# A change to a kernel

A Trainium2 kernel in Tile. Each change is traced through the code before it is run; then its result is given, and at the end why.

## The inputs

From the reference program:

~~~python
kernel_name = 'mk_macaron_d2_jaxref_r8_d034b1'
~~~

The reference program's inputs, by name, type and shape:

~~~text
L0_attn_x: float32 [8, 256, 128]
L0_attn_Wqkv: float32 [384, 128]
L0_attn_Wproj: float32 [128, 128]
L0_attn_bproj: float32 [128]
L0_ffn_norm_g: float32 [128]
L0_ffn_norm_b: float32 [128]
L0_ffn_slot_g: float32 [128]
L0_ffn_slot_b: float32 [128]
L0_ffn_scale: float32 [1]
L0_ffn_slot_embeds: float32 [16, 64, 128]
L0_ffn_Wg: float32 [16, 128, 256]
L0_ffn_bg: float32 [16, 256]
L0_ffn_Wu: float32 [16, 128, 256]
L0_ffn_bu: float32 [16, 256]
L0_ffn_Wd: float32 [16, 256, 128]
L0_ffn_bd: float32 [16, 128]
L1_attn_Wq: float32 [128, 128]
L1_attn_Wk: float32 [128, 128]
L1_attn_Wv: float32 [128, 128]
L1_attn_Wo: float32 [128, 128]
L1_attn_bo: float32 [128]
L1_attn_proj: float32 [16, 32, 8]
L1_ffn_w1_w: float32 [512, 128]
L1_ffn_w1_s: float32 [512]
L1_ffn_w2_w: float32 [512, 128]
L1_ffn_w2_s: float32 [512]
L1_ffn_h1_w: float32 [512, 512]
L1_ffn_h1_s: float32 [512]
L1_ffn_h2_w: float32 [512, 512]
L1_ffn_h2_s: float32 [512]
L1_ffn_w3_w: float32 [128, 512]
L1_ffn_w3_s: float32 [128]
~~~

## The kernel

This version passes the check below. Lines that stand in the diff are not repeated here, as marked.

~~~python
from contextlib import ExitStack
import concourse.bass as bass
import concourse.tile as tile
from concourse import mybir
from concourse.bass import ts
from concourse.masks import make_identity
from concourse._compat import with_exitstack
F32 = mybir.dt.float32
AF = mybir.ActivationFunctionType
ALU = mybir.AluOpType
AX = mybir.AxisListType
P = 128
@with_exitstack
# ... lines 14 to 49 stand in the diff
        if turn[0] % 2:
            nc.vector.tensor_copy(dst, src)
        else:
            nc.scalar.copy(dst, src)
    def load(name, shape, src=None, eng=nc.sync):
# ... lines 55 to 85 stand in the diff
    w1 = load("w1T", [P, NH])
    w2w = load("w2T", [P, NH])
    s1 = load("s1", [P, NO])
# ... lines 89 to 97 stand in the diff
    wv = load("WvT", [P, D])
    wo = load("WoT", [P, D])
    bo = load("bo", [P, D], i["bo"].partition_broadcast(P))
    proj = load("projT", [P, M])
    ident = const.tile([P, P], F32, tag="ident", name="ident")
    make_identity(nc, ident)
    def block_mask(n, value, name):
        w = P // n
        t = const.tile([P, n], F32, tag=name, name=name)
        nc.gpsimd.memset(t, value)
        nc.gpsimd.affine_select(
            out=t, in_=t, compare_op=ALU.is_ge, fill=0.0, base=0,
            pattern=[[-w, n]], channel_multiplier=1,
        )
        nc.gpsimd.affine_select(
            out=t, in_=t, compare_op=ALU.is_ge, fill=0.0, base=w - 1,
            pattern=[[w, n]], channel_multiplier=-1,
        )
        return t
    m16 = block_mask(H, 1.0, "m16")
# ... lines 118 to 164 stand in the diff
        proj.unsqueeze(1).to_broadcast([P, H, M]),
# ... lines 166 to 175 stand in the diff
            got = front(n)
            if before is not None:
# ... lines 178 to 521 stand in the diff
    from concourse.bass_utils import run_bass_kernel_spmd
    def get(name):
        return np.asarray(inputs[name])
    def columns(a):
# ... lines 526 to 540 stand in the diff
        **{k + "T": get("L1_attn_" + k).T for k in ("Wq", "Wk", "Wv", "Wo")},
        "bo": get("L1_attn_bo"),
        "projT": get("L1_attn_proj").transpose(0, 2, 1).reshape(P, -1),
        **{k + "T": get(f"L1_ffn_{k}_w").T for k in ("w1", "w2", "h1", "h2", "w3")},
        "s1": columns(get("L1_ffn_w1_s")),
        "s2": columns(get("L1_ffn_w2_s")),
        "hs1": columns(get("L1_ffn_h1_s")),
        "hs2": columns(get("L1_ffn_h2_s")),
        "s3": get("L1_ffn_w3_s"),
    }
    nc = bacc.Bacc("TRN2", target_bir_lowering=False, num_devices=1)
    arrays, aps = {}, {}
    for name, a in laid.items():
        a = np.ascontiguousarray(a)
        arrays[f"in_{name}"] = a
        aps[name] = nc.dram_tensor(
            f"in_{name}", a.shape, mybir.dt.from_np(a.dtype), kind="ExternalInput"
        ).ap()
    out = nc.dram_tensor("out_0", (8, 256, 128), F32, kind="ExternalOutput").ap()
    with tile.TileContext(nc) as tc:
        macaron_kernel(tc, aps, out)
    return run_bass_kernel_spmd(nc, [arrays], core_ids=[0]).results[0]["out_0"]
~~~

## The check

Each version is built for the chip and then run in the instruction-level simulator with its race detector on. The run must end, and the outputs must be finite and agree with the reference within bounds. A version can fail by a data race, a semaphore race, a deadlock, NaN or inf, wrong values, a read of memory that it has not written, or a refusal by the build. The simulator fills memory that was never written with NaN and refuses most reads of bytes that still belong to an earlier tile. Tile gives a tile its slot at its first write; tiles of one tag take their slots in the order in which the code first writes them, while other ready work may be reordered; a deadlock over slots is found when the kernel is built.

## Change 1, to the kernel above

~~~diff
--- before.py
+++ after.py
@@ -14,36 +14,36 @@
 def macaron_kernel(ctx: ExitStack, tc: tile.TileContext, i: dict, out: bass.AP):
     nc = tc.nc
     B, N, D = out.shape
-    G, BG = 2, 4
     TT = N // P
-    NT = BG * TT
+    NT = B * TT
     E, S, F = 16, 64, 256
     NS = E * S
     NJ = NS // P
     H, DK, M = 16, 8, 32
     NH = 512
     NO = NH // P
+    S1 = S + 1
+    NB = B // 2
     const = ctx.enter_context(tc.tile_pool(name="const", bufs=1))
-    xp = ctx.enter_context(tc.tile_pool(name="xp", bufs=1))
-    yp = ctx.enter_context(tc.tile_pool(name="yp", bufs=2))
-    ytp = ctx.enter_context(tc.tile_pool(name="ytp", bufs=3))
+    yp = ctx.enter_context(tc.tile_pool(name="yp", bufs=8))
+    ytp = ctx.enter_context(tc.tile_pool(name="ytp", bufs=4))
     b16 = ctx.enter_context(tc.tile_pool(name="b16", bufs=1))
-    b8 = ctx.enter_context(tc.tile_pool(name="b8", bufs=4))
-    w4 = ctx.enter_context(tc.tile_pool(name="w4", bufs=7))
-    w2 = ctx.enter_context(tc.tile_pool(name="w2", bufs=4))
+    b8 = ctx.enter_context(tc.tile_pool(name="b8", bufs=8))
+    w4 = ctx.enter_context(tc.tile_pool(name="w4", bufs=6))
+    wep = ctx.enter_context(tc.tile_pool(name="wep", bufs=4))
     sm = ctx.enter_context(tc.tile_pool(name="sm", bufs=4))
     psa = ctx.enter_context(tc.tile_pool(name="psa", bufs=3, space=bass.MemoryType.PSUM))
     psb = ctx.enter_context(tc.tile_pool(name="psb", bufs=2, space=bass.MemoryType.PSUM))
-    def pa(shape):
-        return psa.tile(shape, F32, tag="a", name="pa")
-    def pb(shape):
-        return psb.tile(shape, F32, tag="b", name="pb")
-    def t4(shape):
-        return w4.tile(shape, F32, tag="w4", name="t4")
-    def t2(shape):
-        return w2.tile(shape, F32, tag="w2", name="t2")
-    def t8(shape):
-        return b8.tile(shape, F32, tag="b8", name="t8")
+    def pa(shape, name="pa"):
+        return psa.tile(shape, F32, tag="a", name=name)
+    def pb(shape, name="pb"):
+        return psb.tile(shape, F32, tag="b", name=name)
+    def t4(shape, name="t4"):
+        return w4.tile(shape, F32, tag="w4", name=name)
+    def t8(shape, name="t8"):
+        return b8.tile(shape, F32, tag="b8", name=name)
+    def small(shape, name, bufs=None):
+        return sm.tile(shape, F32, tag=name, name=name, bufs=bufs)
     turn = [0]
     def evacuate(dst, src):
         turn[0] += 1
@@ -55,31 +55,23 @@
         t = const.tile(shape, F32, tag=name, name=name)
         eng.dma_start(t, i[name] if src is None else src)
         return t
-    xs = [xp.tile([P, NT, D], F32, tag=f"x{g}", name=f"x{g}") for g in range(G)]
+    x = const.tile([P, NT, D], F32, tag="x", name="x")
     xin = i["L0_attn_x"].rearrange("b (p t) d -> p b t d", t=TT)
     xout = out.rearrange("b (p t) d -> p b t d", t=TT)
-    def x_of(g):
-        return xs[g].rearrange("p (b t) d -> p b t d", t=TT)
-    nc.sync.dma_start(x_of(0), xin[:, 0:BG])
-    se_raw = t4([P, NJ, D])
+    def x_of(b, n=1):
+        return x[:, b * TT : (b + n) * TT, :].rearrange("p (b t) d -> p b t d", t=TT)
+    for q in range(4):
+        nc.sync.dma_start(x_of(2 * q, 2), xin[:, 2 * q : 2 * q + 2])
+    se_raw = t4([P, NJ, D], "se_raw")
     nc.scalar.dma_start(se_raw, i["slot_embeds"].rearrange("(j p) d -> p j d", p=P))
-    ng = load("norm_g", [P, 1])
-    nb = load("norm_b", [P, 1])
-    sg = load("slot_g", [P, 1])
-    sb = load("slot_b", [P, 1])
-    sc = load("scale", [P, 1], i["scale"].partition_broadcast(P))
-    nc.sync.dma_start(x_of(1), xin[:, BG : 2 * BG])
-    wg = const.tile([P, E, F], F32, tag="wg", name="wg")
-    wu = const.tile([P, E, F], F32, tag="wu", name="wu")
-    wd = const.tile([P, E, 2, D], F32, tag="wd", name="wd")
-    bg = load("bg", [P, E, 2], eng=nc.scalar)
-    bu = load("bu", [P, E, 2], eng=nc.scalar)
-    bd = load("bd", [P, E], eng=nc.scalar)
-    for q in range(4):
-        e4 = slice(4 * q, 4 * q + 4)
-        nc.sync.dma_start(wg[:, e4, :], i["Wg"][e4].rearrange("e d f -> d e f"))
-        nc.gpsimd.dma_start(wu[:, e4, :], i["Wu"][e4].rearrange("e d f -> d e f"))
-        nc.sync.dma_start(wd[:, e4], i["Wd"][e4].rearrange("e (c p) o -> p e c o", p=P))
+    sg = load("slot_g", [P, 1], eng=nc.scalar)
+    sb = load("slot_b", [P, 1], eng=nc.scalar)
+    sc = load("scale", [P, 1], i["scale"].partition_broadcast(P), eng=nc.scalar)
+    ng = load("norm_g", [P, 1], eng=nc.scalar)
+    nb = load("norm_b", [P, 1], eng=nc.scalar)
+    bg = load("bg", [P, E, 2], eng=nc.gpsimd)
+    bu = load("bu", [P, E, 2], eng=nc.gpsimd)
+    bd = load("bd", [P, E, D], i["bd"].partition_broadcast(P), eng=nc.gpsimd)
     wqkv = load("WqkvT", [P, 3 * D])
     wproj = load("WprojT", [P, D])
     bproj = load("bproj", [P, D], i["bproj"].partition_broadcast(P))
@@ -89,9 +81,7 @@
     s2 = load("s2", [P, NO])
     hs1 = load("hs1", [P, NO])
     hs2 = load("hs2", [P, NO])
-    h1w = load("h1T", [P, NO, NH], i["h1T"].rearrange("(k p) o -> p k o", p=P))
-    h2w = load("h2T", [P, NO, NH], i["h2T"].rearrange("(k p) o -> p k o", p=P))
-    w3 = load("w3T", [P, NO, D], i["w3T"].rearrange("(k p) o -> p k o", p=P))
+    w3s = load("w3T", [P, NO, D], i["w3T"].rearrange("(k p) o -> p k o", p=P))
     s3 = load("s3", [P, D], i["s3"].partition_broadcast(P))
     wq = load("WqT", [P, D])
     wk = load("WkT", [P, D])
@@ -118,47 +108,52 @@
     half16 = block_mask(H, 0.5, "half16")
     m4 = block_mask(4, 1.0, "m4")
     EPS = 1e-5
-    eps = const.tile([P, 1], F32, tag="eps", name="eps")
-    nc.gpsimd.memset(eps, EPS)
-    eps2 = const.tile([P, 1], F32, tag="eps2", name="eps2")
-    nc.gpsimd.memset(eps2, EPS * EPS)
-    def normalize(y, x, twice):
-        mv = sm.tile([P, NT, 2], F32, tag="mv", name="mv")
-        for t in range(NT):
-            st = sm.tile([P, 6], F32, tag="st", name="st")
+    power = const.tile([P, NJ], F32, tag="power", name="power")
+    nc.gpsimd.memset(power, -0.5)
+    def normalize(y, x, n, twice):
+        mv = small([P, n, 2], "mv")
+        for t in range(n):
+            st = small([P, 6], "st")
             nc.vector.bn_stats(st, x[:, t, :])
             nc.vector.bn_aggr(mv[:, t, :], st)
-        sd = sm.tile([P, NT], F32, tag="sd", name="sd")
-        if twice:
-            nc.scalar.activation(sd, mv[:, :, 1], AF.Sqrt, bias=eps2, scale=1.0 + EPS)
-        else:
-            nc.scalar.activation(sd, mv[:, :, 1], AF.Sqrt, bias=eps, scale=1.0)
-        rs = sm.tile([P, NT], F32, tag="rs", name="rs")
-        nc.vector.reciprocal(rs, sd)
-        for t in range(NT):
-            nc.vector.tensor_scalar(
+        rs = small([P, n], "rs")
+        nc.gpsimd.tensor_scalar(
+            rs, mv[:, :, 1], 1.0 + EPS if twice else 1.0, EPS * EPS if twice else EPS,
+            ALU.mult, ALU.add,
+        )
+        nc.gpsimd.tensor_tensor(rs, rs, power[:, 0:n], ALU.pow)
+        for t in range(n):
+            nc.gpsimd.tensor_scalar(
                 y[:, t, :], x[:, t, :], mv[:, t, 0:1], rs[:, t : t + 1], ALU.subtract, ALU.mult
             )
-    def transposed(y, half, finish):
-        pt = pb([P, 4, P])
-        for t in range(4):
-            nc.tensor.transpose(pt[:, t, :], y[:, 4 * half + t, :], ident)
-        yt = ytp.tile([P, 512], F32, tag="yt", name="yt")
+    def norm(tiles, twice):
+        n = len(tiles)
+        y = yp.tile([P, n, D], F32, tag="y", name="y")
+        normalize(y, x[:, tiles[0] : tiles[0] + n, :], n, twice)
+        return y
+    def transposed(y, n, finish):
+        pt = pb([P, n, P], "pty")
+        for t in range(n):
+            nc.tensor.transpose(pt[:, t, :], y[:, t, :], ident)
+        yt = ytp.tile([P, n * P], F32, tag="yt", name="yt")
         finish(yt, pt.rearrange("p t c -> p (t c)"))
         return yt
     gs = const.tile([P, 1], F32, tag="gs", name="gs")
     bs = const.tile([P, 1], F32, tag="bs", name="bs")
     nc.vector.tensor_mul(gs, sg, sc)
     nc.vector.tensor_mul(bs, sb, sc)
-    se_n = t4([P, NJ, D])
-    normalize(se_n, se_raw, False)
-    seT = const.tile([P, NS], F32, tag="seT", name="seT")
-    pse = pa([P, NJ, P])
+    se_n = t4([P, NJ, D], "se_n")
+    normalize(se_n, se_raw, NJ, False)
+    seT = [const.tile([P, NJ, 2, S], F32, tag=f"seT{k}", name=f"seT{k}") for k in range(2)]
+    pse = pa([P, NJ, P], "pse")
     for j in range(NJ):
         nc.tensor.transpose(pse[:, j, :], se_n[:, j, :], ident)
     nc.vector.tensor_scalar(
-        seT, pse.rearrange("p j c -> p (j c)"), gs, bs, ALU.mult, ALU.add
+        seT[0].rearrange("p j k s -> p (j k s)"), pse.rearrange("p j c -> p (j c)"),
+        gs, bs, ALU.mult, ALU.add,
     )
+    for k in range(2):
+        nc.gpsimd.tensor_copy(seT[1][:, :, k, :], seT[0][:, :, 1 - k, :])
     pbd = const.tile([P, H, M], F32, tag="pbd", name="pbd")
     nc.gpsimd.tensor_tensor(
         pbd,
@@ -166,10 +161,8 @@
         m16.unsqueeze(2).to_broadcast([P, H, M]),
         ALU.mult,
     )
-    s3h = const.tile([P, D], F32, tag="s3h", name="s3h")
-    nc.gpsimd.tensor_scalar(s3h, s3, 0.5, None, ALU.mult)
-    w3s = const.tile([P, NO, D], F32, tag="w3s", name="w3s")
-    nc.gpsimd.tensor_tensor(w3s, w3, s3h.unsqueeze(1).to_broadcast([P, NO, D]), ALU.mult)
+    nc.gpsimd.tensor_scalar(s3, s3, 0.5, None, ALU.mult)
+    nc.gpsimd.tensor_tensor(w3s, w3s, s3.unsqueeze(1).to_broadcast([P, NO, D]), ALU.mult)
     def pipelined(items, front, back):
         before = None
         for n in items:
@@ -178,344 +171,361 @@
                 back(*before)
             before = (n, got)
         back(*before)
-    def moe(g, y):
-        x = xs[g]
+    def dispatch(b, y, slots):
         def affine(dst, src):
             nc.vector.tensor_scalar(dst, src, ng, nb, ALU.mult, ALU.add)
-        yt = [transposed(y, half, affine) for half in range(2)]
-        slots = b16.tile([P, NJ, BG, 2, S], F32, tag="slots", name="slots")
-        comb = [t8([P, NJ, N]) for _ in range(BG)]
-        rsum = sm.tile([P, NT], F32, tag="rsum", name="rsum", bufs=2)
-        ssum = sm.tile([P, NT], F32, tag="ssum", name="ssum", bufs=2)
-        def keys(b):
-            return yt[b // 2][:, (b % 2) * N : (b % 2 + 1) * N]
-        def combine_front(b, t):
-            pl = pa([P, NS])
-            for h in range(2):
-                nc.tensor.matmul(
-                    pl[:, ts(h, 512)], keys(b)[:, ts(t, P)], seT[:, ts(h, 512)],
-                    start=True, stop=True,
-                )
-            mx = sm.tile([P, 1], F32, tag="mx", name="mx")
+        yt = transposed(y, TT, affine)
+        se = seT[b % 2].rearrange("p j k s -> p j (k s)")
+        comb = t8([P, NJ, N], "comb")
+        for h in range(2):
+            pl = pa([P, 4, N], "pl")
+            for j in range(4):
+                nc.tensor.matmul(pl[:, j, :], se[:, 4 * h + j, :], yt, start=True, stop=True)
+            raw = comb[:, 4 * h : 4 * h + 4, :]
+            nc.scalar.copy(raw, pl)
+            mx = small([P, 4], "mx")
             nc.vector.tensor_reduce(mx, pl, AX.X, ALU.max, negate=True)
-            ex = t4([P, NS])
-            n = b * TT + t
-            nc.scalar.activation(ex, pl, AF.Exp, bias=mx, accum_out=ssum[:, n : n + 1])
-            return ex
-        def combine_back(b, t, ex):
-            pt = pa([P, NJ, P])
-            for j in range(NJ):
-                nc.tensor.transpose(pt[:, j, :], ex[:, ts(j, P)], ident)
-            for h in range(2):
-                evacuate(comb[b][:, ts(h, 4), ts(t, P)], pt[:, ts(h, 4), :])
-        def dispatch_front(b, h):
-            pl = pa([P, 4, N])
-            for j in range(4):
-                nc.tensor.matmul(
-                    pl[:, j, :], seT[:, ts(4 * h + j, P)], keys(b), start=True, stop=True
-                )
-            mx = sm.tile([P, 4], F32, tag="mx4", name="mx4")
-            nc.vector.tensor_reduce(mx, pl, AX.X, ALU.max, negate=True)
-            ex = t4([P, 4, N])
-            su = sm.tile([P, 4], F32, tag="su4", name="su4")
+            ex = t4([P, 4, N], "ex")
+            su = small([P, 4], "su")
             for j in range(4):
                 nc.scalar.activation(
-                    ex[:, j, :], pl[:, j, :], AF.Exp,
+                    ex[:, j, :], raw[:, j, :], AF.Exp,
                     bias=mx[:, j : j + 1], accum_out=su[:, j : j + 1],
                 )
-            rs = sm.tile([P, 4], F32, tag="rs4", name="rs4")
+            rs = small([P, 4], "rsu")
             nc.vector.reciprocal(rs, su)
             nc.gpsimd.tensor_tensor(ex, ex, rs.unsqueeze(2).to_broadcast([P, 4, N]), ALU.mult)
-            return ex
-        def dispatch_back(b, h, ex):
-            pt = pa([P, TT, 4, P])
+            pt = pa([P, TT, 4, P], "pt")
+            dm = t4([P, TT, 4 * P], "dm")
             for t in range(TT):
                 for j in range(4):
                     nc.tensor.transpose(pt[:, t, j, :], ex[:, j, ts(t, P)], ident)
-            dm = t4([P, TT, 4 * P])
+                evacuate(dm[:, t, :], pt[:, t].rearrange("p j c -> p (j c)"))
+            po = pb([P, 4, 2, S], "pos")
             for t in range(TT):
-                evacuate(dm[:, t, :], pt[:, t].rearrange("p j c -> p (j c)"))
-            po = pb([P, 4, P])
-            for t in range(TT):
-                nc.tensor.matmul(
-                    po.rearrange("p j s -> p (j s)"), y[:, b * TT + t, :], dm[:, t, :],
+                nc.tensor.matmul(
+                    po.rearrange("p j k s -> p (j k s)"), y[:, t, :], dm[:, t, :],
                     start=(t == 0), stop=(t == TT - 1),
                 )
+            blocks = slice(1, 3) if b % 2 else slice(0, 4, 3)
             nc.vector.tensor_scalar(
-                slots[:, 4 * h : 4 * h + 4, b].rearrange("p j k s -> p j (k s)"), po, ng, nb,
-                ALU.mult, ALU.add,
-            )
-        steps = []
-        for b in range(BG):
-            for k in range(2):
-                steps += [(dispatch_front, dispatch_back, b, k), (combine_front, combine_back, b, k)]
-        pipelined(steps, lambda s: s[0](*s[2:]), lambda s, ex: s[1](*s[2:], ex))
-        nc.vector.reciprocal(rsum, ssum)
-        nc.vector.tensor_scalar_mul(rsum, rsum, 0.5)
-        def expert_front(e):
-            pe = pa([P, 2, 2, BG * S])
-            rhs = slots[:, e // 2, :, e % 2, :]
-            for k, w in enumerate((wg, wu)):
+                slots[:, 4 * h : 4 * h + 4, b // 2, blocks, 0:S], po, ng, nb, ALU.mult, ALU.add
+            )
+        pm = small([P, N], "pm", bufs=2)
+        nc.vector.tensor_reduce(pm, comb.rearrange("p j n -> p n j"), AX.X, ALU.max)
+        pt = pb([P, TT, P], "ptm")
+        for t in range(TT):
+            nc.tensor.transpose(pt[:, t, :], pm[:, ts(t, P)], ident)
+        mn = small([P, TT], "mn")
+        nc.vector.tensor_reduce(mn, pt, AX.X, ALU.max)
+        pbc = pb([P, N], "pbc")
+        for t in range(TT):
+            nc.tensor.matmul(
+                pbc[:, ts(t, P)], mn[:, t : t + 1].to_broadcast([P, P]), ident,
+                start=True, stop=True,
+            )
+        mb = small([P, N], "mb", bufs=2)
+        nc.scalar.copy(mb, pbc)
+        for h in range(2):
+            raw = comb[:, 4 * h : 4 * h + 4, :]
+            nc.gpsimd.tensor_tensor(
+                raw, raw, mb.unsqueeze(1).to_broadcast([P, 4, N]), ALU.subtract
+            )
+            nc.scalar.activation(raw, raw, AF.Exp)
+        return comb
+    def experts(slots):
+        eo = slots.rearrange("p j a k s -> p j (a k s)").rearrange(
+            "p j (b n) -> p j b n", n=2 * S1
+        )
+        def front(e):
+            we = wep.tile([P, 6 * P], F32, tag="we", name="we")
+            nc.sync.dma_start(we, i["We"][e])
+            rhs = slots[:, e // 2, :, e % 2 :: 2, 0:S]
+            ht = t4([P, 2, B * S], "ht")
+            for c in range(2):
+                pe = pa([P, 2, B * S], "pe")
+                for k in range(2):
+                    nc.tensor.matmul(
+                        pe[:, k, :], we[:, ts(2 * k + c, P)], rhs, start=True, stop=True
+                    )
+                ga = w4.tile([P, B * S], F32, tag="ga", name="ga", bufs=3)
+                nc.scalar.activation(ga, pe[:, 0, :], AF.Gelu, bias=bg[:, e, c : c + 1])
+                nc.vector.scalar_tensor_tensor(
+                    ht[:, c, :], pe[:, 1, :], bu[:, e, c : c + 1], ga, ALU.add, ALU.mult
+                )
+            return we, ht
+        def back(e, got):
+            we, ht = got
+            j, k = e // 2, e % 2
+            po = pb([P, NB, P], "poe")
+            for q in range(NB):
                 for c in range(2):
                     nc.tensor.matmul(
-                        pe[:, k, c, :], w[:, e, ts(c, P)], rhs, start=True, stop=True
+                        po[:, q, :], ht[:, c, ts(q, P)], we[:, ts(4 + c, P)],
+                        start=(c == 0), stop=(c == 1),
                     )
-            ga = t2([P, 2, BG * S])
-            ht = t2([P, 2, BG * S])
-            for c in range(2):
-                nc.scalar.activation(ga[:, c, :], pe[:, 0, c, :], AF.Gelu, bias=bg[:, e, c : c + 1])
-                nc.vector.scalar_tensor_tensor(
-                    ht[:, c, :], pe[:, 1, c, :], bu[:, e, c : c + 1], ga[:, c, :], ALU.add, ALU.mult
-                )
-            return ht
-        def expert_back(e, ht):
-            po = pb([P, BG * S])
-            for c in range(2):
-                nc.tensor.matmul(po, wd[:, e, c, :], ht[:, c, :], start=(c == 0), stop=(c == 1))
-            nc.vector.tensor_scalar(
-                slots[:, e // 2, :, e % 2, :], po.rearrange("p (b s) -> p b s", b=BG),
-                bd[:, e : e + 1], None, ALU.add,
-            )
-        pipelined(range(E), expert_front, expert_back)
-        def out_front(b):
-            pt = pa([P, NJ, P])
+            for u in range(2):
+                rows = slice(u * S, (u + 1) * S)
+                nc.vector.tensor_tensor(
+                    eo[rows, j, (u ^ k) :: 2, 0:D], po[rows],
+                    bd[rows, e, :].unsqueeze(1).to_broadcast([S, NB, D]), ALU.add,
+                )
+            if k:
+                nc.gpsimd.memset(eo[:, j, :, D : D + 1], 2.0)
+        pipelined(range(E), front, back)
+        return eo
+    def combine(b, comb, eo):
+        po = pb([P, TT, 256], "poc")
+        for t in range(TT):
             for j in range(NJ):
-                nc.tensor.transpose(
-                    pt[:, j, :], slots[:, j, b].rearrange("p k s -> p (k s)"), ident
-                )
-            eo = t4([P, NJ, D])
-            for h in range(2):
-                evacuate(eo[:, ts(h, 4), :], pt[:, ts(h, 4), :])
-            return eo
-        def out_back(b, eo):
-            for t in range(TT):
-                n = b * TT + t
-                po = pb([P, D])
-                for j in range(NJ):
-                    nc.tensor.matmul(
-                        po, comb[b][:, j, ts(t, P)], eo[:, j, :],
-                        start=(j == 0), stop=(j == NJ - 1),
-                    )
-                nc.vector.scalar_tensor_tensor(
-                    x[:, n, :], po, rsum[:, n : n + 1], x[:, n, :], ALU.mult, ALU.add
-                )
-        pipelined(range(BG), out_front, out_back)
-    def plus_bias(x, bias):
-        nc.gpsimd.tensor_tensor(x, x, bias.unsqueeze(1).to_broadcast([P, NT, D]), ALU.add)
-    def project(x, b, ot, w):
-        po = pb([P, TT, D])
+                nc.tensor.matmul(
+                    po[:, t, 0 : D + 1], comb[:, j, ts(t, P)], eo[:, j, b, 0 : D + 1],
+                    start=(j == 0), stop=(j == NJ - 1),
+                )
+        rc = small([P, TT], "rc")
+        nc.vector.reciprocal(rc, po[:, :, D])
+        for t in range(TT):
+            n = b * TT + t
+            nc.vector.scalar_tensor_tensor(
+                x[:, n, :], po[:, t, 0:D], rc[:, t : t + 1], x[:, n, :], ALU.mult, ALU.add
+            )
+    def tiles(b, n=1):
+        return list(range(b * TT, (b + n) * TT))
+    def plus_bias(b, bias):
+        xb = x[:, ts(b, TT), :]
+        nc.gpsimd.tensor_tensor(xb, xb, bias.unsqueeze(1).to_broadcast([P, TT, D]), ALU.add)
+    def project(b, ot, w):
+        po = pb([P, TT, D], "pop")
         for t in range(TT):
             nc.tensor.matmul(po[:, t, :], ot[:, ts(t, P)], w, start=True, stop=True)
         xb = x[:, ts(b, TT), :]
         nc.vector.tensor_tensor(xb, po, xb, ALU.add)
-    def linear_attention(g, y):
-        x = xs[g]
-        yt = [transposed(y, half, evacuate) for half in range(2)]
-        plus_bias(x, bproj)
-        def features(b):
-            keys = yt[b // 2][:, (b % 2) * N : (b % 2 + 1) * N]
-            pq = pa([P, 2, 512])
-            kv = pq[:, 0, :].rearrange("p (k t c) -> p k t c", k=2, t=TT)
+    def linear_front(b, y):
+        yt = transposed(y, TT, evacuate)
+        plus_bias(b, bproj)
+        pq = pa([P, 2, 512], "pq")
+        kv = pq[:, 0, :].rearrange("p (k t c) -> p k t c", k=2, t=TT)
+        for t in range(TT):
+            nc.tensor.matmul(
+                kv[:, :, t, :], yt[:, ts(t, P)], wqkv[:, D : 3 * D], start=True, stop=True
+            )
+        nc.tensor.matmul(pq[:, 1, 0:N], wqkv[:, 0:D], yt, start=True, stop=True)
+        kq = t4([P, 2, 2, N], "kq")
+        nc.vector.tensor_scalar(kq[:, :, 1, :], pq[:, :, 0:N], 0.0, None, ALU.min)
+        nc.scalar.activation(kq[:, :, 1, :], kq[:, :, 1, :], AF.Exp)
+        nc.vector.scalar_tensor_tensor(
+            kq[:, :, 0, :], pq[:, :, 0:N], 0.0, kq[:, :, 1, :], ALU.max, ALU.add
+        )
+        v1 = small([P, TT, D + 1], "vl", bufs=2)
+        nc.scalar.copy(v1[:, :, 0:D], kv[:, 1])
+        nc.gpsimd.memset(v1[:, :, D : D + 1], 1.0)
+        return kq, v1
+    def linear_back(b, got):
+        kq, v1 = got
+        pk = pb([P, D + 1], "pk")
+        for t in range(TT):
+            nc.tensor.matmul(
+                pk, kq[:, 0, 0, ts(t, P)], v1[:, t, :], start=(t == 0), stop=(t == TT - 1)
+            )
+        kv = small([P, D + H], "kvl", bufs=2)
+        nc.vector.tensor_tensor(
+            kv[:, 0:D].rearrange("p (h d) -> p h d", h=H),
+            pk[:, 0:D].rearrange("p (h d) -> p h d", h=H),
+            m16.unsqueeze(2).to_broadcast([P, H, DK]), ALU.mult,
+        )
+        nc.vector.tensor_scalar(kv[:, D : D + H], m16, pk[:, D : D + 1], None, ALU.mult)
+        po = pb([P, TT, 256], "pol")
+        for t in range(TT):
+            nc.tensor.matmul(
+                po[:, t, 0 : D + H], kq[:, 1, 0, ts(t, P)], kv, start=True, stop=True
+            )
+        project(b, divided(po, D, H, 1e-6), wproj)
+    def divided(po, at, n, eps):
+        rd = small([P, TT, n], "rd")
+        nc.vector.tensor_scalar(rd, po[:, :, at : at + n], eps, None, ALU.add)
+        nc.vector.reciprocal(rd, rd)
+        oh = small([P, TT, D], "oh", bufs=2)
+        nc.vector.tensor_tensor(
+            oh.rearrange("p t (h d) -> p t h d", h=n),
+            po[:, :, 0:D].rearrange("p t (h d) -> p t h d", h=n),
+            rd.unsqueeze(3).to_broadcast([P, TT, n, D // n]), ALU.mult,
+        )
+        pt = pb([P, TT, P], "pto")
+        for t in range(TT):
+            nc.tensor.transpose(pt[:, t, :], oh[:, t, :], ident)
+        ot = small([P, N], "ot", bufs=2)
+        evacuate(ot, pt.rearrange("p t c -> p (t c)"))
+        return ot
+    def glu_in(y):
+        yt = transposed(y, 4, evacuate)
+        h0 = t8([P, NO, 512], "h0")
+        for o in range(NO):
+            ph = pa([P, 2, 512], "ph")
+            nc.tensor.matmul(ph[:, 0, :], w1[:, ts(o, P)], yt, start=True, stop=True)
+            nc.tensor.matmul(ph[:, 1, :], w2w[:, ts(o, P)], yt, start=True, stop=True)
+            si = w4.tile([P, 512], F32, tag="ga", name="si", bufs=3)
+            nc.scalar.activation(si, ph[:, 0, :], AF.Silu, scale=s1[:, o : o + 1])
+            nc.vector.scalar_tensor_tensor(
+                h0[:, o, :], ph[:, 1, :], s2[:, o : o + 1], si, ALU.mult, ALU.mult
+            )
+        return h0
+    def hidden(h, w, s):
+        to = t8([P, NO, 512], "h")
+        for o in range(NO):
+            ph = pa([P, 512], "ph1")
+            for c in range(NO):
+                nc.tensor.matmul(
+                    ph, w[:, c, ts(o, P)], h[:, c, :], start=(c == 0), stop=(c == NO - 1)
+                )
+            nc.scalar.activation(to[:, o, :], ph, AF.Gelu, scale=s[:, o : o + 1])
+        return to
+    def glu_out(k, h):
+        po = pb([P, 4, D], "pog")
+        for t in range(4):
+            for c in range(NO):
+                nc.tensor.matmul(
+                    po[:, t, :], h[:, c, ts(t, P)], w3s[:, c, :],
+                    start=(c == 0), stop=(c == NO - 1),
+                )
+        xk = x[:, 4 * k : 4 * k + 4, :]
+        nc.vector.tensor_tensor(xk, po, xk, ALU.add)
+    def favor_front(b, y):
+        yt = transposed(y, TT, evacuate)
+        plus_bias(b, bo)
+        pq = pa([P, 2, 2, N], "pq")
+        nc.tensor.matmul(pq[:, 0, 0, :], wq, yt, start=True, stop=True)
+        nc.tensor.matmul(pq[:, 0, 1, :], wk, yt, start=True, stop=True)
+        for t in range(TT):
+            nc.tensor.matmul(
+                pq[:, 1, 0, ts(t, P)], yt[:, ts(t, P)], wv, start=True, stop=True
+            )
+        qk = t4([P, 2, 2, N], "qk")
+        nc.scalar.activation(qk[:, 0], pq[:, 0], AF.Copy, scale=DK ** -0.5)
+        nc.gpsimd.tensor_tensor(qk[:, 1], qk[:, 0], qk[:, 0], ALU.mult)
+        v1 = small([P, TT, 4, M + 1], "v1", bufs=2)
+        for t in range(TT):
+            nc.vector.tensor_copy(
+                v1[:, t, :, 0:M], pq[:, 1, 0, ts(t, P)].rearrange("p (c d) -> p c d", c=4)
+            )
+        nc.gpsimd.memset(v1[:, :, :, M : M + 1], 1.0)
+        phi = [t4([P, TT, 512], "phi") for _ in range(2)]
+        for k in (1, 0):
             for t in range(TT):
-                nc.tensor.matmul(
-                    kv[:, :, t, :], keys[:, ts(t, P)], wqkv[:, D : 3 * D], start=True, stop=True
-                )
-            nc.tensor.matmul(pq[:, 1, 0:N], wqkv[:, 0:D], keys, start=True, stop=True)
-            kq = t4([P, 2, 512])
-            low = t2([P, 2, N])
-            nc.vector.tensor_scalar(low, pq[:, :, 0:N], 0.0, None, ALU.min)
-            nc.scalar.activation(low, low, AF.Exp)
-            nc.vector.scalar_tensor_tensor(
-                kq[:, :, 0:N], pq[:, :, 0:N], 0.0, low, ALU.max, ALU.add
-            )
-            v1 = sm.tile([P, TT, D + 1], F32, tag="v1", name="v1")
-            nc.scalar.copy(v1[:, :, 0:D], kv[:, 1])
-            nc.gpsimd.memset(v1[:, :, D : D + 1], 1.0)
-            return kq, v1
-        def sums(b, kq, v1):
-            pk = pb([P, D + 1])
+                pw = pa([P, 2, 512], "pw")
+                nc.tensor.matmul(
+                    pw[:, 0, :], qk[:, 0, k, ts(t, P)], pbd.rearrange("p h m -> p (h m)"),
+                    start=True, stop=True,
+                )
+                nc.tensor.matmul(
+                    pw[:, 1, 0:H], qk[:, 1, k, ts(t, P)], half16, start=True, stop=True
+                )
+                xw = pw[:, 0, :].rearrange("p (h m) -> p h m", h=H)
+                mx = small([P, H], "mx16")
+                nc.vector.tensor_reduce(mx, xw, AX.X, ALU.max)
+                nc.vector.tensor_tensor(mx, pw[:, 1, 0:H], mx, ALU.add)
+                u = phi[k][:, t, :]
+                nc.vector.tensor_tensor(
+                    u.rearrange("p (h m) -> p h m", h=H), xw,
+                    mx.unsqueeze(2).to_broadcast([P, H, M]), ALU.subtract,
+                )
+                nc.scalar.activation(u, u, AF.Exp)
+                nc.gpsimd.tensor_scalar(u, u, 1e-6, None, ALU.add)
+        return v1, phi
+    def favor_back(b, got):
+        v1, phi = got
+        pk = pb([P, 4, M + 1], "pkf")
+        for c in range(4):
             for t in range(TT):
                 nc.tensor.matmul(
-                    pk, kq[:, 0, ts(t, P)], v1[:, t, :], start=(t == 0), stop=(t == TT - 1)
-                )
-            m = m16.unsqueeze(2).to_broadcast([P, H, DK])
-            nc.vector.tensor_tensor(
-                kq[:, 0, N : N + D].rearrange("p (h d) -> p h d", h=H),
-                pk[:, 0:D].rearrange("p (h d) -> p h d", h=H), m, ALU.mult,
-            )
-            nc.vector.tensor_scalar(
-                kq[:, 0, N + D : N + 2 * D].rearrange("p (h d) -> p h d", h=H),
-                m, pk[:, D : D + 1], None, ALU.mult,
-            )
-        def divide(b, kq):
-            pn = pb([P, 2, N])
-            for k in range(2):
-                nc.tensor.matmul(
-                    pn[:, k, :], kq[:, 0, N + k * D : N + (k + 1) * D], kq[:, 1, 0:N],
-                    start=True, stop=True,
-                )
-            den = t2([P, N])
-            nc.vector.tensor_scalar(den, pn[:, 1, :], 1e-6, None, ALU.add)
-            nc.vector.reciprocal(den, den)
-            nc.vector.tensor_tensor(kq[:, 1, N : 2 * N], pn[:, 0, :], den, ALU.mult)
-        got = [features(b) for b in range(BG)]
-        for b in range(BG):
-            sums(b, *got[b])
-        for b in range(BG):
-            divide(b, got[b][0])
-        for b in range(BG):
-            project(x, b, got[b][0][:, 1, N : 2 * N], wproj)
-    def glu(g, y):
-        x = xs[g]
-        yt = [transposed(y, half, evacuate) for half in range(2)]
-        h0 = [t8([P, NO, 512]) for _ in range(2)]
-        for k in range(2):
-            for o in range(NO):
-                ph = pa([P, 2, 512])
-                nc.tensor.matmul(ph[:, 0, :], w1[:, ts(o, P)], yt[k], start=True, stop=True)
-                nc.tensor.matmul(ph[:, 1, :], w2w[:, ts(o, P)], yt[k], start=True, stop=True)
-                si = t2([P, 512])
-                nc.scalar.activation(si, ph[:, 0, :], AF.Silu, scale=s1[:, o : o + 1])
-                nc.vector.scalar_tensor_tensor(
-                    h0[k][:, o, :], ph[:, 1, :], s2[:, o : o + 1], si, ALU.mult, ALU.mult
-                )
-        def hidden(h, w, s):
-            to = t8([P, NO, 512])
-            for o in range(NO):
-                ph = pa([P, 512])
-                for c in range(NO):
-                    nc.tensor.matmul(
-                        ph, w[:, c, ts(o, P)], h[:, c, :], start=(c == 0), stop=(c == NO - 1)
-                    )
-                nc.scalar.activation(to[:, o, :], ph, AF.Gelu, scale=s[:, o : o + 1])
-            return to
-        h1 = [hidden(h, h1w, hs1) for h in h0]
-        h2 = [hidden(h, h2w, hs2) for h in h1]
-        for k in range(2):
-            po = pb([P, 4, D])
-            for t in range(4):
-                for c in range(NO):
-                    nc.tensor.matmul(
-                        po[:, t, :], h2[k][:, c, ts(t, P)], w3s[:, c, :],
-                        start=(c == 0), stop=(c == NO - 1),
-                    )
-            xk = x[:, 4 * k : 4 * k + 4, :]
-            nc.vector.tensor_tensor(xk, po, xk, ALU.add)
-    def favor_attention(g, y):
-        x = xs[g]
-        yt = [transposed(y, half, evacuate) for half in range(2)]
-        plus_bias(x, bo)
-        def heads(b):
-            keys = yt[b // 2][:, (b % 2) * N : (b % 2 + 1) * N]
-            pq = pa([P, 2, 2, N])
-            nc.tensor.matmul(pq[:, 0, 0, :], wq, keys, start=True, stop=True)
-            nc.tensor.matmul(pq[:, 0, 1, :], wk, keys, start=True, stop=True)
-            for t in range(TT):
-                nc.tensor.matmul(
-                    pq[:, 1, 0, ts(t, P)], keys[:, ts(t, P)], wv, start=True, stop=True
-                )
-            qk = t4([P, 2, 2, N])
-            nc.scalar.activation(qk[:, 0], pq[:, 0], AF.Copy, scale=DK ** -0.5)
-            nc.gpsimd.tensor_tensor(qk[:, 1], qk[:, 0], qk[:, 0], ALU.mult)
-            v1 = sm.tile([P, TT, 4, M + 1], F32, tag="v1", name="v1")
-            for t in range(TT):
-                nc.vector.tensor_copy(
-                    v1[:, t, :, 0:M], pq[:, 1, 0, ts(t, P)].rearrange("p (c d) -> p c d", c=4)
-                )
-            nc.gpsimd.memset(v1[:, :, :, M : M + 1], 1.0)
-            return qk, v1
-        def phi_front(step):
-            qk, v1, phi, k, t = step
-            pw = pa([P, 2, 512])
-            nc.tensor.matmul(
-                pw[:, 0, :], qk[:, 0, k, ts(t, P)], pbd.rearrange("p h m -> p (h m)"),
-                start=True, stop=True,
-            )
-            nc.tensor.matmul(
-                pw[:, 1, 0:H], qk[:, 1, k, ts(t, P)], half16, start=True, stop=True
-            )
-            xw = pw[:, 0, :].rearrange("p (h m) -> p h m", h=H)
-            mx = sm.tile([P, H], F32, tag="mx16", name="mx16")
-            nc.vector.tensor_reduce(mx, xw, AX.X, ALU.max)
-            nc.vector.tensor_tensor(mx, pw[:, 1, 0:H], mx, ALU.add)
-            u = phi[k][:, t, :]
-            nc.vector.tensor_tensor(
-                u.rearrange("p (h m) -> p h m", h=H), xw,
-                mx.unsqueeze(2).to_broadcast([P, H, M]), ALU.subtract,
-            )
-            nc.scalar.activation(u, u, AF.Exp)
-            nc.gpsimd.tensor_scalar(u, u, 1e-6, None, ALU.add)
-        def sums(v1, phi):
-            pk = pb([P, 4, M + 1])
+                    pk[:, c, :], phi[1][:, t, ts(c, P)], v1[:, t, c, :],
+                    start=(t == 0), stop=(t == TT - 1),
+                )
+        kv = small([P, 4, M + 4], "kv", bufs=2)
+        nc.vector.tensor_tensor(
+            kv[:, :, 0:M].rearrange("p c (j d) -> p c j d", j=4),
+            pk[:, :, 0:M].rearrange("p c (j d) -> p c j d", j=4),
+            m4.unsqueeze(1).unsqueeze(3).to_broadcast([P, 4, 4, DK]), ALU.mult,
+        )
+        nc.vector.tensor_tensor(
+            kv[:, :, M : M + 4], pk[:, :, M : M + 1].to_broadcast([P, 4, 4]),
+            m4.unsqueeze(1).to_broadcast([P, 4, 4]), ALU.mult,
+        )
+        pt = pa([P, TT, 4, P], "ptq")
+        qt = t4([P, TT, 4, P], "qt")
+        for t in range(TT):
             for c in range(4):
-                for t in range(TT):
-                    nc.tensor.matmul(
-                        pk[:, c, :], phi[1][:, t, ts(c, P)], v1[:, t, c, :],
-                        start=(t == 0), stop=(t == TT - 1),
-                    )
-            kv = sm.tile([P, 4, M + 4], F32, tag="kv", name="kv")
+                nc.tensor.transpose(pt[:, t, c, :], phi[0][:, t, ts(c, P)], ident)
+            evacuate(qt[:, t], pt[:, t])
+        po = pb([P, TT, 4, M + 4], "pof")
+        for t in range(TT):
             for c in range(4):
-                nc.vector.tensor_tensor(
-                    kv[:, c, 0:M].rearrange("p (j d) -> p j d", j=4),
-                    pk[:, c, 0:M].rearrange("p (j d) -> p j d", j=4),
-                    m4.unsqueeze(2).to_broadcast([P, 4, DK]), ALU.mult,
-                )
-                nc.vector.tensor_scalar(kv[:, c, M : M + 4], m4, pk[:, c, M : M + 1], None, ALU.mult)
-            pt = pa([P, TT, 4, P])
-            qt = t4([P, TT, 4, P])
-            for t in range(TT):
-                for c in range(4):
-                    nc.tensor.transpose(pt[:, t, c, :], phi[0][:, t, ts(c, P)], ident)
-                evacuate(qt[:, t], pt[:, t])
-            return kv, qt
-        def divide(kv, qt):
-            po = pb([P, TT, 4, M + 4])
-            for t in range(TT):
-                for c in range(4):
-                    nc.tensor.matmul(
-                        po[:, t, c, :], qt[:, t, c, :], kv[:, c, :], start=True, stop=True
-                    )
-            rd = sm.tile([P, TT * 4, 4], F32, tag="rd", name="rd")
-            pof = po.rearrange("p t c n -> p (t c) n")
-            nc.vector.tensor_scalar(rd, pof[:, :, M : M + 4], 1e-6 * M, None, ALU.add)
-            nc.vector.reciprocal(rd, rd)
-            oh = sm.tile([P, TT * 4, M], F32, tag="oh", name="oh", bufs=2)
-            nc.vector.tensor_tensor(
-                oh.rearrange("p c (j d) -> p c j d", j=4),
-                pof[:, :, 0:M].rearrange("p c (j d) -> p c j d", j=4),
-                rd.unsqueeze(3).to_broadcast([P, TT * 4, 4, DK]), ALU.mult,
-            )
-            pt = pb([P, TT, P])
-            for t in range(TT):
-                nc.tensor.transpose(
-                    pt[:, t, :], oh[:, 4 * t : 4 * t + 4, :].rearrange("p c d -> p (c d)"), ident
-                )
-            ot = sm.tile([P, N], F32, tag="ot", name="ot", bufs=2)
-            evacuate(ot, pt.rearrange("p t c -> p (t c)"))
-            return ot
-        def front(b):
-            qk, v1 = heads(b)
-            phi = [t4([P, TT, 512]) for _ in range(2)]
-            for k in (1, 0):
-                for t in range(TT):
-                    phi_front((qk, v1, phi, k, t))
-            return v1, phi
-        def back(b, got):
-            project(x, b, divide(*sums(*got)), wo)
-        pipelined(range(BG), front, back)
-    layers = [moe, linear_attention, moe, glu, favor_attention, glu]
-    def norm(n, g):
-        y = yp.tile([P, NT, D], F32, tag="y", name="y")
-        normalize(y, xs[g], layers[n] is moe)
-        return y
-    ys = [norm(0, g) for g in range(G)]
-    for n, layer in enumerate(layers):
-        for g in range(G):
-            layer(g, ys[g])
-            if n + 1 < len(layers):
-                ys[g] = norm(n + 1, g)
-            else:
-                nc.sync.dma_start(xout[:, g * BG : (g + 1) * BG], x_of(g))
+                nc.tensor.matmul(
+                    po[:, t, c, :], qt[:, t, c, :], kv[:, c, :], start=True, stop=True
+                )
+        rd = small([P, TT * 4, 4], "rdf")
+        pof = po.rearrange("p t c n -> p (t c) n")
+        nc.vector.tensor_scalar(rd, pof[:, :, M : M + 4], 1e-6 * M, None, ALU.add)
+        nc.vector.reciprocal(rd, rd)
+        oh = small([P, TT, D], "oh", bufs=2)
+        nc.vector.tensor_tensor(
+            oh.rearrange("p t (c j d) -> p (t c) j d", c=4, j=4),
+            pof[:, :, 0:M].rearrange("p c (j d) -> p c j d", j=4),
+            rd.unsqueeze(3).to_broadcast([P, TT * 4, 4, DK]), ALU.mult,
+        )
+        pt2 = pb([P, TT, P], "pto")
+        for t in range(TT):
+            nc.tensor.transpose(pt2[:, t, :], oh[:, t, :], ident)
+        ot = small([P, N], "ot", bufs=2)
+        evacuate(ot, pt2.rearrange("p t c -> p (t c)"))
+        project(b, ot, wo)
+    def moe(ys, after):
+        slots = b16.tile([P, NJ, NB, 4, S1], F32, tag="slots", name="slots")
+        combs = [dispatch(b, ys[b], slots) for b in range(B)]
+        eo = experts(slots)
+        for b in range(B):
+            combine(b, combs[b], eo)
+            after(b)
+    ys = [norm(tiles(b), True) for b in range(B)]
+    waiting = []
+    nexts = {}
+    def then_linear(b):
+        waiting.append((b, linear_front(b, norm(tiles(b), False))))
+        if len(waiting) > 1:
+            linear_done()
+    def linear_done():
+        b, got = waiting.pop(0)
+        linear_back(b, got)
+        nexts[b] = norm(tiles(b), True)
+    moe(ys, then_linear)
+    linear_done()
+    h1w, h2w = [], []
+    def then_glu(b):
+        if b == 0:
+            for w, name in ((h1w, "h1T"), (h2w, "h2T")):
+                t = t8([P, NO, NH], name)
+                nc.sync.dma_start(t, i[name].rearrange("(k p) o -> p k o", p=P))
+                w.append(t)
+        if b % 2:
+            nexts[b // 2] = norm(tiles(b - 1, 2), False)
+    moe([nexts[b] for b in range(B)], then_glu)
+    def glu(ys, after):
+        for q in range(2):
+            ks = (2 * q, 2 * q + 1)
+            h = [glu_in(ys[k]) for k in ks]
+            h = [hidden(a, h1w[0], hs1) for a in h]
+            h = [hidden(a, h2w[0], hs2) for a in h]
+            for k, a in zip(ks, h):
+                glu_out(k, a)
+                after(k)
+    def then_favor(k):
+        for b in (2 * k, 2 * k + 1):
+            nexts[b] = norm(tiles(b), False)
+    glu([nexts[k] for k in range(NB)], then_favor)
+    pipelined(range(B), lambda b: favor_front(b, nexts[b]), favor_back)
+    glu(
+        [norm(tiles(2 * k, 2), False) for k in range(NB)],
+        lambda k: nc.sync.dma_start(xout[:, 2 * k : 2 * k + 2], x_of(2 * k, 2)),
+    )
 def kernel(**inputs):
     import numpy as np
     import concourse.bacc as bacc
@@ -526,15 +536,23 @@
         a = a.reshape(*a.shape[:-1], -1, P)
         return np.moveaxis(a, -1, 0)
     f0 = "L0_ffn_"
+    wd = get(f0 + "Wd")
     laid = {
         "L0_attn_x": get("L0_attn_x"),
         "slot_embeds": get(f0 + "slot_embeds").reshape(-1, P),
         **{k: get(f0 + k).reshape(P, 1) for k in ("norm_g", "norm_b", "slot_g", "slot_b")},
         "scale": get(f0 + "scale"),
-        **{k: get(f0 + k) for k in ("Wg", "Wu", "Wd")},
+        "We": np.concatenate(
+            [
+                get(f0 + "Wg"),
+                get(f0 + "Wu"),
+                wd.reshape(wd.shape[0], 2, P, P).transpose(0, 2, 1, 3).reshape(-1, P, 2 * P),
+            ],
+            axis=2,
+        ),
         "bg": columns(get(f0 + "bg")),
         "bu": columns(get(f0 + "bu")),
-        "bd": get(f0 + "bd").T,
+        "bd": get(f0 + "bd"),
         "WqkvT": get("L0_attn_Wqkv").T,
         "WprojT": get("L0_attn_Wproj").T,
         "bproj": get("L0_attn_bproj"),
~~~

### Trace

1. The diff, hunk by hunk.
   - Setup: NT=16, S1=65, NB=4. Pool bufs become yp 8, ytp 4, b16 1, b8 8, w4 6, wep 4 and sm 4. PSUM keeps psa 3 and psb 2.
   - Loads: one `x` tile replaces two. `wg`, `wu`, `wd`, `h1w` and `h2w` leave const, and `bd` grows to [P,E,D].
   - Normalization: Sqrt and reciprocal become `ALU.pow` on GpSimd. `seT` becomes two tiles.
   - `w3s` and `s3` are scaled in place.
   - MoE: raw logits go into `comb`, `slots` is padded to 65, experts stream `we`, and expert output overwrites `slots`.
   - Attention and GLU are split per batch or per pair, and `h1T`/`h2T` load into `t8` tiles.
   - Host: `We` is packed, and `bd` is no longer transposed.

2. PSUM space. The largest `pa` tile is 1024 fp32 (`pe` [P,2,512], `pt` [P,2,4,128]), which is 4096 B or 2 banks; times 3 that is 6 banks. The largest `pb` tile is 512 fp32 (`pos`, `poe`, `poc`), so 2 slots take 2 banks. The total is 8 of 8, and each matmul output stays within 512 columns. PSUM fits.

3. Do the swapped expert halves line up?
   - For b=0 the blocks are `slice(0, 4, 3)`, so k=0 goes to block 0 and k=1 to block 3. For b=1, `seT[1]` holds k=1 first, so block 1 is k=1 and block 2 is k=0.
   - The read `e % 2 :: 2` gives blocks 0,2 for an even expert and 1,3 for an odd one. Both match.
   - The write `eo[rows, j, (u ^ k) :: 2, 0:D]` puts k=0 in rows 0-63 of even batches and rows 64-127 of odd ones. k=1 takes the others, which is the partition order of each `comb`. Indices agree.

4. Does the overlay destroy inputs? `eo` for block j covers 4·4·65 = 1040 = 8·130 floats of `slots`. `pipelined` traces front(0), front(1), back(0), front(2), back(1), and so on to front(15), back(14), back(15). Thus front(2j+1) reads block j before back(2j) writes it. Combine reads columns 0:129: 0:128 come from the adds and 128 from the 2.0 memset after the odd expert. Every byte read has a writer under `eo`.

5. Softmax for combine. `pm` is the maximum over j, the transpose and second reduce give a maximum per token, and the matmul of the broadcast `mn` with `ident` yields mn[n] on every partition. `raw` is subtracted after the dispatch `Exp` reads it. Column 128 sums to 2·sum, and its reciprocal is the old 0.5/sum. GpSimd sees only `raw` and `mb`, both SBUF. Values agree.

6. Host packing. `We` is 256+256+256 = 768 = 6P columns. `ts(2*k+c)` picks Wg or Wu, and `ts(4+c)` picks the Wd chunk with f on partitions. Shapes agree.

7. Slot lifetimes.
   - b8: 8 combs fill it. In the second MoE `h1T` takes comb 0's slot, and `h2T` waits for combine(1), which needs neither weight. A GLU pair then needs 2+2+2 = 6 beside the two weights.
   - w4 in favor: phi(n) 2, qk(n+1) 1, phi(n+1) 2 and qt(n) 1 make 6 of 6.
   - y peaks at 8 of 8 near the end of the first MoE, with `linear_front` finishing each of its y tiles.
   - No cycle is visible.

8. Do all pools fit together in SBUF? All are entered on one ExitStack, so they coexist. Bytes per partition for const, with tiny tiles rounded to 32 B:
   - x 8192; five [P,1] loads 160; bg and bu 256; bd 16·128·4 = 8192
   - wqkv 1536; wproj and bproj 1024; w1 and w2 4096; four scale vectors 128; w3s 2048; s3 512
   - wq, wk, wv, wo 2048; bo 512; proj 128; ident 512; masks 160; power 32; gs and bs 64; seT 2·4096 = 8192; pbd 2048
   - Sum: 39840.

9. The other pools.
   - yp 8·2048 = 16384; ytp 4·2048 = 8192; b16 8·4·4·65·4 = 33280; b8 8·8192 = 65536
   - w4 6·4096 = 24576, plus `ga` 3·2048 = 6144; wep 4·3072 = 12288
   - Running sum with const: 39840+16384+8192+33280+65536+24576+6144+12288 = 206240.

10. The sm pool: mv 256, st 128, rs 128, mx 128, su 128, rsu 128, pm 2048, mn 128, mb 2048, rc 128, vl 2112, kvl 1152, rd 512, oh 2048, ot 2048, v1 2112, mx16 256, kv 1152, rdf 512. The sum is 17152. The grand total is 223392 B.

11. The limit. The Trainium skill's SBUF page gives 224 KiB active per partition, less 16 KiB of DMA-descriptor scratch, so about 208 KiB = 212992 B usable. The total exceeds that by 10400 B. Against the bare 229376 B it would fit with 5984 B to spare, so the verdict turns on the scratch reservation. This kernel issues GpSimd DMAs, which use that ring.

12. Cross-check with the passing version.
   - Const holds wg, wu, wd 49152, h1w and h2w 16384 and about 22080 of the rest, near 87616.
   - xp 8192, yp 8192, ytp 6144, b16 16384, b8 32768, w4 28672, w2 8192 and sm about 12700 bring it to about 208900 B.
   - That lies under 212992, so the passing code does not contradict the limit. The change frees 65536 B of const weights but adds 32768 in b8, 16896 in b16, 12288 in wep, 8192 in yp, 8192 in bd and 4096 in seT, among others, for a net growth near 14.5 KB.

13. Could rounding explain the excess? Dropping all 32 B padding recovers well under 2 KB, against 10.4 KB over. It cannot.

14. Weighing. Data flow, PSUM and slot order close on the printed lines. The `pow` on GpSimd has legal memories; the Trainium skill does not say whether that ALU op is refused. The first obstacle met is the pool allocation at build time, independent of schedule. The forecast is a refusal for lack of SBUF space, the remaining doubt being whether the full 16 KiB is withheld.

Verdict before the run: the build refuses it (chance of passing: 30 in 100).

### Result

The version was refused by the build.

~~~text
ValueError: Not enough space for pool "sm" with 16.75 kb per partition, max_allocated=0 in MemoryType.SB. There was 6.4375 kb per partition left
  Pool allocated at kernel.py:34
  line 579, in kernel: macaron_kernel(tc, aps, out)
~~~

## Trying a fix

Steps 8 to 11 found this. Step 10's 17152 B is the message's 16.75 kb; 6.4375 kb left is 6592 B, so 10560 B must go. Spare buffers can: `ytp` 4 to 2 frees 4096, `w4` 6 to 5 frees 4096, `wep` 4 to 3 frees 3072.

~~~diff
--- before.py
+++ after.py
@@ -27,9 +27,9 @@
     const = ctx.enter_context(tc.tile_pool(name="const", bufs=1))
     yp = ctx.enter_context(tc.tile_pool(name="yp", bufs=8))
-    ytp = ctx.enter_context(tc.tile_pool(name="ytp", bufs=4))
+    ytp = ctx.enter_context(tc.tile_pool(name="ytp", bufs=2))
     b16 = ctx.enter_context(tc.tile_pool(name="b16", bufs=1))
     b8 = ctx.enter_context(tc.tile_pool(name="b8", bufs=8))
-    w4 = ctx.enter_context(tc.tile_pool(name="w4", bufs=6))
-    wep = ctx.enter_context(tc.tile_pool(name="wep", bufs=4))
+    w4 = ctx.enter_context(tc.tile_pool(name="w4", bufs=5))
+    wep = ctx.enter_context(tc.tile_pool(name="wep", bufs=3))
     sm = ctx.enter_context(tc.tile_pool(name="sm", bufs=4))
     psa = ctx.enter_context(tc.tile_pool(name="psa", bufs=3, space=bass.MemoryType.PSUM))
~~~

The cuts free 11264 B, leaving 17856 B for the 17152 B of `sm`. In code order one `yt` and two `we` tiles live at once. Favor peaks at five w4 tiles: two old `phi`, `qk`, two new `phi`; `qk` is dead before `qt`. Remaining risks are faults hidden until now: `h2T` is written before `combine(1)` frees its slot, and `ALU.pow` on GpSimd is untried. A pass is likelier than not. Chance of passing: 66 in 100.

The patched version passed the check.

The run confirms that the cuts make room for `sm`, and that `h2T` ahead of `combine(1)` in code order, its write waiting for the slot, and `ALU.pow` on GpSimd, both doubted in the forecast, pass this check; the patched version was not run on a chip. The patch cures the fault for the check. No two of the three cuts free enough. Given up are buffers that allow overlap: two for `yt`, one for `w4`, one for `we`. The change's design stays.

## Why change 1 failed

This is an SBUF overrun, reported for `sm`, the last SBUF pool in the code. The deciding rule is that all SBUF pools on the one ExitStack coexist, so their slots must fit together in what the SBUF page of the Trainium skill gives as usable, roughly 208 KiB per partition. Before the change, fewer `yp`, `ytp` and `b8` buffers, smaller `slots`, `bd` and `seT` storage and no `wep` kept the total under that limit, at about 208900 B by step 12, despite the expert weights in const.

On a chip. The build refuses this version, so no program exists and nothing reaches a chip.

The trace in hindsight. The forecast was right, and steps 8 to 11 decided it. The excess of 10400 B in step 11 is 160 B below the 10560 B that were missing, a difference that the printed lines do not explain. One figure in step 12 is false: the growth "8192 in bd" should be 8128, since the old [P, E] tile held 64 B; the conclusion stands. The refusal agrees with the 16 KiB scratch being withheld.

Step 14 left open whether `pow` on GpSimd is refused; the patched version keeps that line and passes. Step 7's "6 of 6" for w4 in favor counts one tile too many in code order: `qk(n+1)` has had its last use before `qt(n)` is written, so five suffice, and the patched version passes with five. Its 2+2+2 = 6 for a GLU pair in `b8` overcounts likewise: in code order at most three of those tiles are live at once. Its reading that `h2T` can wait for `combine(1)` is borne out, as is its finding of no cycle for `b8` and `yp`, which the patch leaves alone.

To carry over. When a change alters `bufs` or tile sizes, add in bytes all SBUF pools that are open at the same time, the small-tile pool included, against about 208 KiB per partition; weights moved out of a constant pool do not by themselves show that the total shrinks.
